# A change to a kernel

A Trainium2 kernel in raw Bass. Each change is traced through the code before it is run; then its result is given, and at the end why.

## The inputs

The reference program's inputs, by name, type and shape:

~~~text
x: float32 [16, 48, 48, 96]
L0_conv_in_proj_w: float32 [384, 96]
L0_conv_conv_w: float32 [3, 3, 1, 192]
L0_conv_conv_b: float32 [192]
L0_conv_x_proj_w: float32 [4, 38, 192]
L0_conv_dt_proj_w: float32 [4, 192, 6]
L0_conv_dt_proj_b: float32 [4, 192]
L0_conv_A_log: float32 [4, 192, 16]
L0_conv_Ds: float32 [4, 192]
L0_conv_out_proj_w: float32 [96, 192]
L0_conv_e1_w: float32 [384, 192]
L0_conv_e1_b: float32 [384]
L0_conv_bn1_g: float32 [384]
L0_conv_bn1_b: float32 [384]
L0_conv_bn1_m: float32 [384]
L0_conv_bn1_v: float32 [384]
L0_conv_e2_w: float32 [3, 3, 1, 384]
L0_conv_e2_b: float32 [384]
L0_conv_bn2_g: float32 [384]
L0_conv_bn2_b: float32 [384]
L0_conv_bn2_m: float32 [384]
L0_conv_bn2_v: float32 [384]
L0_conv_e3_w: float32 [96, 384]
L0_conv_e3_b: float32 [96]
L0_conv_se1_w: float32 [48, 96]
L0_conv_se1_b: float32 [48]
L0_conv_se2_w: float32 [96, 48]
L0_conv_se2_b: float32 [96]
L0_ffn_W1: float32 [384, 96]
L0_ffn_b1: float32 [384]
L0_ffn_W2: float32 [96, 384]
L0_ffn_b2: float32 [96]
L1_conv_in_proj_w: float32 [384, 96]
L1_conv_conv_w: float32 [192, 1, 3, 3]
L1_conv_conv_b: float32 [192]
L1_conv_x_proj_w: float32 [4, 38, 192]
L1_conv_dt_proj_w: float32 [4, 192, 6]
L1_conv_dt_proj_b: float32 [4, 192]
L1_conv_A_logs: float32 [768, 16]
L1_conv_Ds: float32 [768]
L1_conv_out_norm_g: float32 [192]
L1_conv_out_norm_b: float32 [192]
L1_conv_out_proj_w: float32 [96, 192]
L1_ffn_W1: float32 [384, 96]
L1_ffn_b1: float32 [384]
L1_ffn_W2: float32 [96, 384]
L1_ffn_b2: float32 [96]
~~~

## The kernel

This version passes the check below. Parts that the changes do not touch are left out, as marked.

~~~python
from contextlib import ExitStack
import numpy as np
import concourse.bass as bass
from concourse import mybir
ALU = mybir.AluOpType
ACT = mybir.ActivationFunctionType
AX = mybir.AxisListType
F32 = mybir.dt.float32
BF16 = mybir.dt.bfloat16
F16 = mybir.dt.float16
FP8 = mybir.dt.float8e5
P = 128
NB, H, W, DM = 16, 48, 48, 96
L = H * W
TT = L // P
DIN, NS, DR = 192, 16, 6
DB = DIN - P
HID = 4 * DM
KT = HID // P
CH = 768
NC = L // CH
HALF = L // 2
SEG = 384
SEGROWS = SEG // W
PADW = W + 2
PAD = PADW * PADW
BANK = 512
NIT = NS * NC
NST = 6
PAIRS = 2
XP1 = 3 * 2 * NS + 2 * DR
XP2 = 3 * 2 * NS
COMMON = [("w_in", 448), ("w_xp1", PAIRS * 3 * XP1), ("w_xp2", PAIRS * 3 * XP2), ("w_dt", PAIRS * 3 * P),
          ("b_dt", NST), ("A_log", NST * NS), ("Ds", NST), ("conv_w", 18), ("conv_b", 2), ("w_out", 2 * DM),
          ("w1", HID), ("b1", KT), ("w2", KT * DM), ("b2", DM)]
ONLY0 = [("e1", 2 * HID), ("bn1", 5 * KT), ("e2", KT * 9), ("bn2", 5 * KT), ("e3", KT * DM), ("e3_b", 1),
         ("e3_row", DM), ("se1", DM // 2), ("se1_b", 1), ("se2", DM), ("se2_row", DM)]
ONLY1 = [("ng", 2), ("nb", 2)]
def columns(layer):
    at, out = 0, {}
    for name, n in COMMON + (ONLY0 if layer == 0 else ONLY1):
        out[name] = (at, n)
        at += n
    return out, at
COLS = [columns(0), columns(1)]
WCOLS = max(COLS[0][1], COLS[1][1])
PER = {
    "x_loaded": 16, "out_stored": 16,
    "in_mean": 1, "in_scaled": 1, "in_centered": 1, "in_squared": 1, "in_var": 1, "in_vareps": 1, "in_sd": 1,
    "in_rstd": 1, "in_normed": 1,
    "ff_mean": 1, "ff_scaled": 1, "ff_centered": 1, "ff_squared": 1, "ff_var": 1, "ff_vareps": 1, "ff_sd": 1,
    "ff_rstd": 1, "ff_normed": 1,
    "unit_full": (37, 35),
    "xT_ready": 2, "pad_cleared": 1, "pad_filled": 4, "conv_tap": 9, "u_ready": 6,
    "st_hi": 8, "st_rest": 8, "st_mid": 8, "st_ready": 8,
    "pre_ready": 18, "pre_taken": 18, "sp_clamped": 18, "sp_exp": 18, "sp_ln": 18, "sp_sum": 18, "sp_w": 18,
    "sp_log1p": 18, "delta_ready": 18, "du_ready": 18,
    "c_bcast": 576, "b_bcast": 288, "c_copied": 576, "da_ready": 288, "dbu_ready": 288, "scanned": 288,
    "hc_ready": 288, "y_summed": 288, "y_full": 6, "y_taken": 6,
    "sz_ready": 4, "y_shifted": 1, "y_merged": 2, "gated": (2, 4),
    "t1_cleared": (1, 0), "t1_ready": (6, 0), "e2_tap": (27, 0), "t2_ready": (3, 0),
    "se_full": (4, 1), "se_mean": (1, 0), "se_hidden": (1, 0), "se_spread": (1, 0), "se_pre": (1, 0),
    "se_row": (1, 0), "e3_scaled": (2, 0), "x_biased": (1, 0),
    "mu_taken": (0, 4), "y_squared": (0, 2), "yvar_eps": (0, 1), "yvar_sd": (0, 1), "yvar_rstd": (0, 1),
    "o_scaled": (0, 4), "x1_ready": (2, 4), "o_done": (0, 4),
    "xq_wide": 1, "xqT_ready": 1, "f_q16": 6, "f_b16": 6, "h_ready": 6, "y_q16": 2, "y_b16": 1, "o_ready": 1,
    "w_loaded": 0, "const_loaded": 0, "A_exp": 0, "bn_eps": 0, "bn_sd": 0, "bn_step": 0, "w_rounded": 0, "setup_done": 0, "passed": 0,
}
def per(name, layer):
    k = PER[name]
    return k[layer] if isinstance(k, tuple) else k
def metaformer(nc, x, wpacks, consts_f, consts_b, mid, out):
    ctx = ExitStack()
    with ctx:
        sem = {n: ctx.enter_context(nc.semaphore(n)) for n in PER}
        def sb(name, shape, dt=F32):
            return ctx.enter_context(nc.sbuf_tensor(name, shape, dt))
        wp = sb("wp", [P, WCOLS])
        cf = sb("consts", [P, 2 * P])
        ident, mean_w = cf[:, 0:P], cf[:, P:2 * P]
        cb = sb("consts_b", [P, 2 * NS * P + P], BF16)
        sel = cb[0:96, 0:2 * NS * P]
        ident_b = cb[:, 2 * NS * P:]
        diag = sb("diag", [P, 9, P])
        An = sb("An", [P, NST * NS])
        Dsum = sb("Dsum", [P, 3])
        w1q8 = sb("w1q8", [P, HID], FP8)
        w2q8 = sb("w2q8", [P, KT * DM], FP8)
        w1q = sb("w1q", [P, HID], BF16)
        w2q = sb("w2q", [P, KT, DM], BF16)
        b1q8 = sb("b1q8", [P, KT], FP8)
        b2q8 = sb("b2q8", [P, DM], FP8)
        b1q = sb("b1q", [P, KT])
        b2q = sb("b2q", [P, DM])
        fold = sb("fold", [P, 2, 2, KT])
        folded = sb("folded", [P, 2, KT])
        wgb = sb("wgb", [P, 2, 2, DM])
        small = sb("small", [P, 6 * TT])
        se = sb("se", [P, 16])
        se_b = sb("se_b", [P, P])
        se_row = sb("se_row", [P, DM])
        XTOK, XT = 0, TT * DM
        U = XT + L
        Y = U + 3 * L
        DD = Y + 3 * L
        ST = DD + 4 * L
        SC = ST + 2 * L
        arena = sb("arena", [P, SC + 12 * CH])
        def view(at, n, dt=F32, rows=(0, P)):
            k = n * {F32: 4, BF16: 2, F16: 2, FP8: 1}[dt] // 4
            a = arena[rows[0]:rows[1], at:at + k]
            return a if dt == F32 else a.bitcast(dt)
        xtok = view(XTOK, TT * DM).rearrange("p (i d) -> p i d", d=DM)
        xT = view(XT, L, rows=(0, DM))
        u = [view(U + j * L, L) for j in range(3)]
        yacc = [view(Y + j * L, L) for j in range(3)]
        delta = [view(DD + k * L, L) for k in range(2)]
        du = [view(DD + (2 + k) * L, L) for k in range(2)]
        stacks = [[view(ST + p * L + k * (L // 2), L, BF16) for k in range(2)] for p in range(PAIRS)]
        dts = [view(ST + p * L, L, rows=(96, 96 + 2 * DR)) for p in range(PAIRS)]
        dA = [view(SC + k * CH, CH) for k in range(2)]
        dBu = [view(SC + (2 + k) * CH, CH) for k in range(2)]
        hs = [view(SC + (4 + k) * CH, CH) for k in range(2)]
        Csb = [view(SC + (6 + k) * CH, CH) for k in range(2)]
        hC = [view(SC + (8 + k) * CH, CH) for k in range(3)]
        sptmp = view(SC + 11 * CH, CH)
        xc = view(SC, TT * DM).rearrange("p (i d) -> p i d", d=DM)
        sq = view(SC + TT * DM, TT * DM).rearrange("p (i d) -> p i d", d=DM)
        pad = [view(DD + k * PAD, PAD).rearrange("p (r c) -> p r c", c=PADW) for k in range(2)]
        conv = view(Y, L)
        rest = [view(DD + 3 * L + k * HALF, HALF) for k in range(2)]
        sz = [view(ST + k * L, L) for k in range(2)]
        yshift = view(DD, L, rows=(0, DB))
        yg = [yacc[0], yacc[1][0:DB, :]]
        t1 = [view(DD + k * PAD, PAD).rearrange("p (r c) -> p r c", c=PADW) for k in range(KT)]
        t2 = u
        e3s = view(SC + 5000, KT * DM).rearrange("p (k d) -> p k d", d=DM)
        e3bias = view(SC + 5300, DM)
        ysq = [view(DD, L), view(DD + L, L, rows=(0, DB))]
        xq8 = view(SC + 2 * TT * DM, TT * DM, FP8).rearrange("p (i d) -> p i d", d=DM)
        xqb = view(SC + 2 * TT * DM + TT * DM // 4, TT * DM, BF16).rearrange("p (i d) -> p i d", d=DM)
        xqT = view(XT, L, BF16, rows=(0, DM))
        f16 = [view(DD + k * (HALF // 2), HALF, F16) for k in range(6)]
        h8 = [view(DD + 3 * HALF + k * (L // 4), L, FP8) for k in range(KT)]
        y16 = view(DD + 3 * HALF + KT * (L // 4), TT * DM, F16).rearrange("p (i d) -> p i d", d=DM)
        xout = view(SC + 7000, TT * DM).rearrange("p (i d) -> p i d", d=DM)
        ps = ctx.enter_context(nc.psum_tensor("ps", [P, 8 * BANK], F32))
        Y_AT, B_AT, C_AT = 0, 5 * BANK, 7 * BANK
        SMALL_AT = 6 * BANK
        def region(k):
            return (k % 2) * 3 * BANK
        def segs(k, rows=(0, P)):
            return ps[rows[0]:rows[1], region(k):region(k) + 3 * BANK].rearrange(
                "p (g x) -> p g x", x=BANK)[:, :, 0:SEG]
        def tok(k, dt=F32):
            return [ps[:, region(k) + g * BANK:region(k) + g * BANK + n * DM].rearrange(
                "p (i d) -> p i d", d=DM) for g, n in ((0, 5), (1, 4))]
        pair_b = ps[:, B_AT:B_AT + 2 * BANK].rearrange("p (g x) -> p g x", x=BANK)[:, :, 0:SEG]
        ps_c = ps[:, C_AT:C_AT + SEG]
        def halves(a):
            return a.rearrange("p (g x) -> p g x", x=SEG)
        block = ctx.enter_context(nc.Block())
        class At:
            layer, image = 0, 0
        def v(name, n):
            k = per(name, At.layer)
            base = 0 if At.layer == 0 else NB * per(name, 0)
            return At.image * k + (base + n)
        def wcol(name):
            at, n = COLS[At.layer][0][name]
            return wp[:, at:at + n]
        def hold(eng):
            eng.sem_inc(sem["passed"], 1)
        def images(eng, body):
            for layer in range(2):
                At.layer = layer
                At.image = 0
                setup(eng, layer)
                with eng.Fori(0, NB) as image:
                    At.image = image
                    body(layer)
        EPS_IN, EPS_FF, EPS_Y, EPS_BN = 1e-6, 1e-5, 1e-5, 1e-5
        SETUP = {}
        def setup(eng, layer):
            name = SETUP["engine"]
            if name == "sync":
                if layer == 1:
                    eng.wait_ge(sem["out_stored"], 16 * NB)
                eng.dma_start(wp[:, 0:COLS[layer][1]], wpacks[layer]).then_inc(sem["w_loaded"], 16)
                if layer == 0:
                    eng.dma_start(cf[:, :], consts_f).then_inc(sem["const_loaded"], 16)
                    eng.dma_start(cb[:, :], consts_b).then_inc(sem["const_loaded"], 16)
                return
            if name == "scalar":
                eng.wait_ge(sem["w_loaded"], 16 * (layer + 1))
                eng.activation(An[:, :], wcol("A_log"), ACT.Exp).then_inc(sem["A_exp"], 1)
                if layer == 0:
                    eng.wait_ge(sem["bn_eps"], 1)
                    eng.activation(folded[:, :, :], folded[:, :, :], ACT.Sqrt).then_inc(sem["bn_sd"], 1)
            if name == "vector":
                setup_vector(eng, layer)
            eng.wait_ge(sem["setup_done"], layer + 1)
            if name == "tensor":
                eng.wait_ge(sem["const_loaded"], 32)
        def setup_vector(dve, layer):
            dve.wait_ge(sem["w_loaded"], 16 * (layer + 1))
            dve.wait_ge(sem["const_loaded"], 32)
            dve.tensor_tensor(Dsum[:, :], wcol("Ds")[:, 0:3], wcol("Ds")[:, 3:6], ALU.add)
            for tap in range(9):
                dve.tensor_scalar(diag[:, tap, :], ident, wcol("conv_w")[:, 9 + tap:10 + tap], None, ALU.mult)
            dve.tensor_copy(w1q8[:, :], wcol("w1"), saturate=False)
            dve.tensor_copy(w2q8[:, :], wcol("w2"), saturate=False)
            dve.tensor_copy(b1q8[:, :], wcol("b1"), saturate=False)
            dve.tensor_copy(b2q8[:, :], wcol("b2"), saturate=False).then_inc(sem["w_rounded"], 1)
            dve.wait_ge(sem["w_rounded"], layer + 1)
            dve.tensor_copy(w1q[:, :], w1q8[:, :])
            dve.tensor_copy(w2q[:, :, :].rearrange("p k d -> p (k d)"), w2q8[:, :])
            dve.tensor_copy(b1q[:, :], b1q8[:, :])
            dve.tensor_copy(b2q[:, :], b2q8[:, :])
            if layer == 0:
                bn = [wcol(f"bn{k}").rearrange("p (q k) -> p q k", k=KT) for k in (1, 2)]
                for k in range(2):
                    i = dve.tensor_scalar(folded[:, k, :], bn[k][:, 4, :], EPS_BN, None, ALU.add)
                i.then_inc(sem["bn_eps"], 1)
                dve.wait_ge(sem["bn_sd"], 1)
                dve.reciprocal(folded[:, :, :], folded[:, :, :]).then_inc(sem["bn_step"], 1)
                dve.wait_ge(sem["bn_step"], 1)
                for k in range(2):
                    dve.tensor_tensor(fold[:, k, 0, :], folded[:, k, :], bn[k][:, 1, :], ALU.mult)
                    i = dve.tensor_tensor(fold[:, k, 1, :], bn[k][:, 0, :], bn[k][:, 3, :], ALU.subtract)
                i.then_inc(sem["bn_step"], 1)
                dve.wait_ge(sem["bn_step"], 2)
                for k in range(2):
                    i = dve.tensor_tensor(fold[:, k, 1, :], fold[:, k, 1, :], fold[:, k, 0, :], ALU.mult)
                i.then_inc(sem["bn_step"], 1)
                dve.wait_ge(sem["bn_step"], 3)
                for k in range(2):
                    dve.tensor_tensor(fold[:, k, 1, :], fold[:, k, 1, :], bn[k][:, 2, :], ALU.add)
            else:
                w_out = wcol("w_out").rearrange("p (k d) -> p k d", d=DM)
                for q, name in enumerate(("ng", "nb")):
                    for k in range(2):
                        dve.tensor_scalar(wgb[:, q, k, :], w_out[:, k, :], wcol(name)[:, k:k + 1], None, ALU.mult)
            dve.wait_ge(sem["A_exp"], layer + 1)
            dve.tensor_scalar(An[:, :], An[:, :], -1.0, None, ALU.mult).then_inc(sem["setup_done"], 1)
        @block.sync
        def _(sp):
            SETUP["engine"] = "sync"
            def body(layer):
                src, dst = (x, mid) if layer == 0 else (mid, out)
                sp.wait_ge(sem["o_ready"], v("o_ready", 0))
                hold(sp)
                sp.wait_ge(sem["out_stored"], v("out_stored", 0))
                hold(sp)
                sp.dma_start(xtok, src[image_at(), :, :, :]).then_inc(sem["x_loaded"], 16)
                sp.wait_ge(sem["o_ready"], v("o_ready", 1))
                hold(sp)
                sp.dma_start(dst[image_at(), :, :, :], xout).then_inc(sem["out_stored"], 16)
            def image_at():
                return At.image
            images(sp, body)
            sp.wait_ge(sem["out_stored"], 16 * 2 * NB)
        MEAN, VAR, SD = small[:, 0:TT], small[:, TT:2 * TT], small[:, 2 * TT:3 * TT]
        RSTD = small[:, 3 * TT:4 * TT]
        VARE = small[:, 4 * TT:5 * TT]
        MEANS = small[:, 5 * TT:6 * TT]
        def wide(stat):
            return stat.unsqueeze(2).to_broadcast([P, TT, DM])
        def ln_vector(dve, k, eps, target, **cast):
            dve.tensor_reduce(MEAN, xtok, AX.X, ALU.add).then_inc(sem[k + "_mean"], 1)
            dve.wait_ge(sem[k + "_mean"], v(k + "_mean", 1))
            dve.tensor_scalar(MEANS, MEAN, 1.0 / DM, None, ALU.mult).then_inc(sem[k + "_scaled"], 1)
            dve.wait_ge(sem[k + "_scaled"], v(k + "_scaled", 1))
            dve.tensor_tensor(xc, xtok, wide(MEANS), ALU.subtract).then_inc(sem[k + "_centered"], 1)
            dve.wait_ge(sem[k + "_squared"], v(k + "_squared", 1))
            dve.tensor_reduce(VAR, sq, AX.X, ALU.add).then_inc(sem[k + "_var"], 1)
            dve.wait_ge(sem[k + "_var"], v(k + "_var", 1))
            dve.tensor_scalar(VARE, VAR, 1.0 / DM, eps, ALU.mult, ALU.add).then_inc(sem[k + "_vareps"], 1)
            dve.wait_ge(sem[k + "_sd"], v(k + "_sd", 1))
            dve.reciprocal(RSTD, SD).then_inc(sem[k + "_rstd"], 1)
            dve.wait_ge(sem[k + "_rstd"], v(k + "_rstd", 1))
            hold(dve)
            dve.tensor_tensor(target, xc, wide(RSTD), ALU.mult, **cast).then_inc(sem[k + "_normed"], 1)
        def ln_scalar(act, k):
            act.wait_ge(sem[k + "_centered"], v(k + "_centered", 1))
            act.activation(sq, xc, ACT.Square).then_inc(sem[k + "_squared"], 1)
            act.wait_ge(sem[k + "_vareps"], v(k + "_vareps", 1))
            act.activation(SD, VARE, ACT.Sqrt).then_inc(sem[k + "_sd"], 1)
        def chunks(pair):
            return list(range(NC)) if pair == 0 else list(range(NC))[::-1]
        def cuts(at):
            out, c = [], 0
            while c < CH:
                n = min(CH - c, BANK - (at + c) % BANK)
                out.append((c, n))
                c += n
            return out
        U_XT, U_IN, U_CONV, U_XP, U_Z, U_TAIL = 0, 2, 6, 8, 16, 20
        U_E1, U_OUT0 = 20, 26
        U_MU, U_OUT1 = 20, 22
        U_Q = (28, 26)
        @block.tensor
        def _(pe):
            SETUP["engine"] = "tensor"
            def claim(k):
                if k >= 2:
                    name, n = released(k - 2)
                    pe.wait_ge(sem[name], v(name, n))
            def released(k):
                q = U_Q[At.layer]
                for first, end, name, n in [
                        (U_XT, U_IN, "xT_ready", 1), (U_IN, U_CONV, "pad_filled", 1), (U_CONV, U_XP, "u_ready", 2),
                        (U_XP, U_Z, "st_rest", 1), (U_Z, U_TAIL, "sz_ready", 1),
                        (q, q + 1, "xqT_ready", 1), (q + 1, q + 7, "f_q16", 1), (q + 7, q + 9, "y_q16", 1)]:
                    if first <= k < end:
                        return name, n * (k - first + 1)
                if At.layer == 0:
                    return ("t1_ready", k - U_E1 + 1) if k < U_OUT0 else ("x1_ready", k - U_OUT0 + 1)
                if k < U_OUT1:
                    return "mu_taken", 2 * (k - U_MU + 1)
                return (("o_scaled", "o_done")[(k - U_OUT1) % 2], 2 * ((k - U_OUT1) // 2) + 2)
            def front(layer):
                pe.wait_ge(sem["o_ready"], v("o_ready", 0))
                pe.wait_ge(sem["in_normed"], v("in_normed", 1))
                for k in range(2):
                    claim(U_XT + k)
                    for i in range(9):
                        mm = pe.transpose(ps[0:DM, region(k) + i * P:region(k) + (i + 1) * P], xc[:, 9 * k + i, :], ident)
                    mm.then_inc(sem["unit_full"], 1)
                pe.wait_ge(sem["xT_ready"], v("xT_ready", 2))
                in_proj(U_IN, (0, P))
                for k in range(2):
                    claim(U_CONV + k)
                    pe.wait_ge(sem["pad_filled"], v("pad_filled", 4))
                    for g in range(3):
                        r = (3 * k + g) * SEGROWS
                        for tap in range(9):
                            dy, dx = tap // 3, tap % 3
                            mm = pe.matmul(segs(U_CONV + k)[:, g, :], diag[:, tap, :],
                                           pad[1][:, r + dy:r + dy + SEGROWS, dx:dx + W], start=(tap == 0), stop=(tap == 8))
                    mm.then_inc(sem["unit_full"], 1)
                pe.wait_ge(sem["u_ready"], v("u_ready", 6))
                for p in range(PAIRS):
                    for h in range(2):
                        for s, (name, m) in enumerate((("w_xp1", XP1), ("w_xp2", XP2))):
                            k = U_XP + 4 * p + 2 * h + s
                            claim(k)
                            w = wcol(name).rearrange("p (a t m) -> p a t m", a=PAIRS, t=3)
                            for g in range(3):
                                for j in range(3):
                                    mm = pe.matmul(segs(k, (0, m))[:, g, :], w[:, p, j, :],
                                                   u[j][:, h * HALF + g * SEG:h * HALF + (g + 1) * SEG],
                                                   start=(j == 0), stop=(j == 2))
                            mm.then_inc(sem["unit_full"], 1)
            def in_proj(first, starts):
                for t, c in enumerate(starts):
                    m = P if first == U_IN or t == 0 else DB
                    for h in range(2):
                        k = first + 2 * t + h
                        claim(k)
                        for g in range(3):
                            mm = pe.matmul(segs(k, (0, m))[:, g, :], wcol("w_in")[0:DM, c:c + m],
                                           xT[:, h * HALF + g * SEG:h * HALF + (g + 1) * SEG], start=True, stop=True)
                        mm.then_inc(sem["unit_full"], 1)
            def pre_delta(s):
                p, j = s // 3, s % 3
                w = wcol("w_dt").rearrange("p (a t m) -> p a t m", a=PAIRS, t=3)
                pe.wait_ge(sem["st_ready"], v("st_ready", 8))
                pe.wait_ge(sem["dbu_ready"], v("dbu_ready", NIT * s))
                for c in range(NC):
                    pe.wait_ge(sem["pre_taken"], v("pre_taken", 3 * s + c))
                    for g in range(2):
                        mm = pe.matmul(pair_b[:, g, :], w[96:96 + 2 * DR, p, j, :],
                                       dts[p][:, c * CH + g * SEG:c * CH + (g + 1) * SEG], start=True, stop=True)
                    mm.then_inc(sem["pre_ready"], 1)
            def spread(o, stack, j, n, at):
                return pe.matmul(o, sel[:, bass.ds(n * (2 * P) + j * DB, P)], stack[0:96, at:at + SEG], start=True, stop=True)
            def add_state(s, it, c, first, last):
                order = chunks(s // 3)
                for a, m in cuts(Y_AT + c * CH):
                    lo = c * CH + a
                    other = lo % BANK != 0 and order.index(c) > order.index(c - 1)
                    if lo % BANK == 0 and m < BANK and c + 1 < NC:
                        other = order.index(c) > order.index(c + 1)
                    mm = pe.matmul(ps[:, Y_AT + lo:Y_AT + lo + m], ident, hC[it % 3][:, a:a + m],
                                   start=first and not other, stop=last, skip_group_check=True)
                return mm
            def scan(s):
                p, j = s // 3, s % 3
                def step(n, c, it, add):
                    pe.wait_ge(sem["c_copied"], v("c_copied", 0) + it * 2)
                    spread(ps_c, stacks[p][1], j, n, c * CH).then_inc(sem["c_bcast"], 1)
                    pe.wait_ge(sem["dbu_ready"], v("dbu_ready", 0) + it)
                    spread(pair_b[:, 0, :], stacks[p][0], j, n, c * CH)
                    spread(pair_b[:, 1, :], stacks[p][0], j, n, c * CH + SEG).then_inc(sem["b_bcast"], 1)
                    if add is not None:
                        add()
                    pe.wait_ge(sem["c_copied"], v("c_copied", 0) + (it * 2 + 1))
                    spread(ps_c, stacks[p][1], j, n, c * CH + SEG).then_inc(sem["c_bcast"], 1)
                def take(it, c, k, first, last):
                    pe.wait_ge(sem["hc_ready"], v("hc_ready", 0) + (it + 1))
                    add_state(s, k, c, first, last).then_inc(sem["y_summed"], 1)
                base = NIT * s
                order = chunks(p)
                pe.wait_ge(sem["pre_taken"], v("pre_taken", 3 * s + 3))
                for k, c in enumerate(order):
                    step(0, c, base + k, None)
                pe.wait_ge(sem["y_taken"], v("y_taken", s))
                for k, c in enumerate(order):
                    step(1, c, base + 3 + k, lambda: take(base + k, c, k, True, False))
                with pe.Fori(1, NS // 2) as m:
                    for q in range(2):
                        for k, c in enumerate(order):
# ... lines 414 to 512 left out
            def body(layer):
                front(layer)
                for s in range(NST):
                    pre_delta(s)
                    scan(s)
                tail(layer)
            images(pe, body)
        @block.scalar
        def _(act):
            SETUP["engine"] = "scalar"
            def full(k):
                act.wait_ge(sem["unit_full"], v("unit_full", k + 1))
            def rows_of(k):
                return slice(k * (H // 2), (k + 1) * (H // 2))
# ... lines 527 to 572 left out
            def softplus(s):
                dl, e = delta[s % 2], du[s % 2]
                for c in range(NC):
                    cols = slice(c * CH, (c + 1) * CH)
                    n = 3 * s + c
                    act.wait_ge(sem["sp_clamped"], v("sp_clamped", n + 1))
                    act.activation(e[:, cols], e[:, cols], ACT.Exp).then_inc(sem["sp_exp"], 1)
                    act.wait_ge(sem["sp_exp"], v("sp_exp", n + 1))
                    act.wait_ge(sem["delta_ready"], v("delta_ready", n))
                    act.activation(sptmp, e[:, cols], ACT.Ln, bias=1.0).then_inc(sem["sp_ln"], 1)
            def scan(s):
# ... lines 584 to 587 left out
                def step(m, q, k, c, it, first):
                    i2 = (3 * q + k) % 2
                    def copy_c(g):
                        act.wait_ge(sem["c_bcast"], v("c_bcast", 0) + (it * 2 + (g + 1)))
                        act.copy(Csb[i2][:, g * SEG:(g + 1) * SEG], ps_c).then_inc(sem["c_copied"], 1)
# ... lines 593 to 598 left out
                    act.activation(dA[i2], dl[:, c * CH:(c + 1) * CH], ACT.Exp,
                                   scale=An[:, bass.ds(m * 2 + (s * NS + q), 1)]).then_inc(sem["da_ready"], 1)
                    copy_c(1)
                def pair_of_states(m, first):
                    for q in range(2):
                        for k, c in enumerate(chunks(p)):
                            step(m, q, k, c, m * 6 + (base + 3 * q + k), first)
                pair_of_states(0, True)
                with act.Fori(1, NS // 2) as m:
                    pair_of_states(m, False)
            def tail(layer):
# ... lines 610 to 668 left out
            def body(layer):
                front(layer)
                nc.scalar.preload_act_table_set("natural_log_exp_and_others")
                for s in range(NST):
                    softplus(s)
                    scan(s)
                tail(layer)
            images(act, body)
        @block.vector
        def _(dve):
            SETUP["engine"] = "vector"
            def full(k):
                dve.wait_ge(sem["unit_full"], v("unit_full", k + 1))
            def front(layer):
                dve.wait_ge(sem["o_ready"], v("o_ready", 0))
                dve.wait_ge(sem["x_loaded"], v("x_loaded", 16))
# ... lines 685 to 702 left out
            def depthwise(img, w, acc, name, n):
                o = acc.rearrange("p (r c) -> p r c", c=W)
                for tap in range(9):
                    dy, dx = tap // 3, tap % 3
                    src = img[:, dy:dy + H, dx:dx + W]
                    if tap == 0:
                        i = dve.tensor_scalar(o, src, w[:, 0:1], None, ALU.mult)
                    else:
                        dve.wait_ge(sem[name], v(name, n + tap))
                        i = dve.scalar_tensor_tensor(out=o, in0=src, scalar=w[:, tap:tap + 1], in1=o, op0=ALU.mult, op1=ALU.add)
                    i.then_inc(sem[name], 1)
# ... lines 714 to 735 left out
            def scan(s):
# ... lines 737 to 756 left out
                def pair_of_states(m, first):
                    for q in range(2):
                        for k, c in enumerate(chunks(p)):
                            step(q, k, c, v("b_bcast", 0) + (m * 6 + (base + 3 * q + k)), first)
                pair_of_states(0, True)
                with dve.Fori(1, NS // 2) as m:
                    pair_of_states(m, False)
            def take_y(s):
                p, j = s // 3, s % 3
                dve.wait_ge(sem["y_summed"], v("y_summed", NIT * (s + 1)))
                if p == 0:
                    i = dve.scalar_tensor_tensor(out=yacc[j], in0=u[j], scalar=Dsum[:, j:j + 1], in1=ps[:, Y_AT:Y_AT + L],
                                                 op0=ALU.mult, op1=ALU.add)
                else:
                    i = dve.tensor_tensor(yacc[j], yacc[j], ps[:, Y_AT:Y_AT + L], ALU.add)
                i.then_inc(sem["y_taken"], 1)
            def tail(layer):
                dve.wait_ge(sem["y_taken"], v("y_taken", 6))
                dve.tensor_tensor(yacc[0].rearrange("p (r c) -> p r c", c=W), yacc[0].rearrange("p (r c) -> p r c", c=W),
                                  yacc[2].rearrange("p (c r) -> p r c", r=H), ALU.add).then_inc(sem["y_merged"], 1)
                dve.wait_ge(sem["y_shifted"], v("y_shifted", 1))
                dve.tensor_tensor(yg[1], yg[1], yshift, ALU.add).then_inc(sem["y_merged"], 1)
                dve.wait_ge(sem["y_merged"], v("y_merged", 2))
                if layer == 0:
                    branch()
                else:
                    norm()
                ln_vector(dve, "ff", EPS_FF, xq8, saturate=False)
                for n in range(6):
                    cols = slice((n % 2) * HALF, (n % 2 + 1) * HALF)
                    dve.wait_ge(sem["f_q16"], v("f_q16", n + 1))
                    dve.tensor_scalar(f16[n], f16[n], b1q[:, n // 2:n // 2 + 1], None, ALU.add).then_inc(sem["f_b16"], 1)
                    dve.wait_ge(sem["f_b16"], v("f_b16", n + 1))
                    hold(dve)
                    dve.tensor_scalar(h8[n // 2][:, cols], f16[n], 0.0, None, ALU.max, saturate=False).then_inc(sem["h_ready"], 1)
                dve.wait_ge(sem["y_q16"], v("y_q16", 2))
                dve.tensor_tensor(y16, y16, b2q[:, :].unsqueeze(1).to_broadcast([P, TT, DM]), ALU.add).then_inc(sem["y_b16"], 1)
                dve.wait_ge(sem["y_b16"], v("y_b16", 1))
                dve.tensor_tensor(xout, xtok, y16, ALU.add).then_inc(sem["o_ready"], 1)
            def branch():
                dve.wait_ge(sem["sz_ready"], v("sz_ready", 4))
                for t in range(2):
                    dve.tensor_tensor(yg[t], yg[t], sz[t][0:(P, DB)[t], :], ALU.mult).then_inc(sem["gated"], 1)
                for t in range(KT):
                    dve.wait_ge(sem["t1_ready"], v("t1_ready", 2 * t + 2))
                    depthwise(t1[t], wcol("e2")[:, 9 * t:9 * t + 9], t2[t], "e2_tap", 9 * t)
                dve.wait_ge(sem["se_hidden"], v("se_hidden", 1))
                dve.tensor_copy(se_b[0:DM // 2, :], se[0:DM // 2, 5:6].to_broadcast([DM // 2, P])).then_inc(sem["se_spread"], 1)
                dve.wait_ge(sem["se_full"], v("se_full", 4))
                dve.tensor_tensor(se_row[:, :], ps[:, SMALL_AT + 16:SMALL_AT + 16 + DM], wcol("se2_row"), ALU.add)\
                    .then_inc(sem["se_pre"], 1)
                dve.wait_ge(sem["se_row"], v("se_row", 1))
                dve.tensor_tensor(e3s, wcol("e3").rearrange("p (k d) -> p k d", d=DM),
                                  se_row[:, :].unsqueeze(1).to_broadcast([P, KT, DM]), ALU.mult).then_inc(sem["e3_scaled"], 1)
                dve.tensor_tensor(e3bias, wcol("e3_row"), se_row[:, :], ALU.mult).then_inc(sem["e3_scaled"], 1)
                dve.wait_ge(sem["e3_scaled"], v("e3_scaled", 2))
                dve.tensor_tensor(xtok, xtok, e3bias.unsqueeze(1).to_broadcast([P, TT, DM]), ALU.add)\
                    .then_inc(sem["x_biased"], 1)
                dve.wait_ge(sem["x_biased"], v("x_biased", 1))
                for h in range(2):
                    full(U_OUT0 + h)
                    for o, n, g in ((9 * h, 5, 0), (9 * h + 5, 4, 1)):
                        i = dve.tensor_tensor(xtok[:, o:o + n, :], tok(U_OUT0 + h)[g], xtok[:, o:o + n, :], ALU.add)
                    i.then_inc(sem["x1_ready"], 1)
                dve.wait_ge(sem["x1_ready"], v("x1_ready", 2))
            def norm():
                for h in range(2):
                    k = U_MU + h
                    full(k)
                    for t, m in ((0, P), (1, DB)):
                        o = yg[t][:, h * HALF:(h + 1) * HALF].rearrange("p (g x) -> p g x", g=3)
                        dve.tensor_tensor(o, o, segs(k, (0, m)), ALU.subtract).then_inc(sem["mu_taken"], 1)
                dve.wait_ge(sem["sz_ready"], v("sz_ready", 4))
                dve.wait_ge(sem["y_squared"], v("y_squared", 2))
                for t in range(2):
                    dve.tensor_tensor(yg[t], yg[t], sz[t][0:(P, DB)[t], :], ALU.mult).then_inc(sem["gated"], 2)
                dve.wait_ge(sem["se_full"], v("se_full", 1))
                dve.tensor_scalar(VARE, ps[:, SMALL_AT:SMALL_AT + TT], EPS_Y, None, ALU.add).then_inc(sem["yvar_eps"], 1)
                dve.wait_ge(sem["yvar_sd"], v("yvar_sd", 1))
                dve.reciprocal(RSTD, SD).then_inc(sem["yvar_rstd"], 1)
                dve.wait_ge(sem["yvar_rstd"], v("yvar_rstd", 1))
                for h in range(2):
                    ka, kb = U_OUT1 + 2 * h, U_OUT1 + 2 * h + 1
                    full(ka)
                    parts = ((9 * h, 5, 0), (9 * h + 5, 4, 1))
                    for o, n, g in parts:
                        r = RSTD[:, o:o + n].unsqueeze(2).to_broadcast([P, n, DM])
                        dve.tensor_tensor(xout[:, o:o + n, :], tok(ka)[g], r, ALU.mult).then_inc(sem["o_scaled"], 1)
                    full(kb)
                    dve.wait_ge(sem["o_scaled"], v("o_scaled", 2 * h + 2))
                    for o, n, g in parts:
                        dve.tensor_tensor(xout[:, o:o + n, :], tok(kb)[g], xout[:, o:o + n, :], ALU.add)\
                            .then_inc(sem["o_done"], 1)
                    dve.wait_ge(sem["o_done"], v("o_done", 2 * h + 2))
                    for o, n, g in parts:
                        dve.tensor_tensor(xtok[:, o:o + n, :], xtok[:, o:o + n, :], xout[:, o:o + n, :], ALU.add)\
                            .then_inc(sem["x1_ready"], 1)
                dve.wait_ge(sem["x1_ready"], v("x1_ready", 4))
            def body(layer):
                front(layer)
                for s in range(NST):
                    softplus(s)
                    scan(s)
                    take_y(s)
                tail(layer)
            images(dve, body)
        @block.gpsimd
        def _(pool):
            SETUP["engine"] = "gpsimd"
            def scan(s):
                base = NIT * s
                def step(q, k, it, first):
                    i2 = (3 * q + k) % 2
                    if not (first and s == 0 and q == 0):
                        pool.wait_ge(sem["y_summed"], v("y_summed", 0) + (it + (1 - 3)))
                    pool.wait_ge(sem["c_copied"], v("c_copied", 0) + (it * 2 + 2))
                    pool.wait_ge(sem["scanned"], v("scanned", 0) + (it + 1))
                    pool.tensor_tensor(hC[k], hs[i2], Csb[i2], ALU.mult).then_inc(sem["hc_ready"], 1)
                def pair_of_states(m, first):
                    for q in range(2):
                        for k in range(NC):
                            step(q, k, m * 6 + (base + 3 * q + k), first)
                pair_of_states(0, True)
                with pool.Fori(1, NS // 2) as m:
                    pair_of_states(m, False)
            def softplus(s):
                e = du[s % 2]
                for c in range(NC):
                    n = 3 * s + c
                    pool.wait_ge(sem["sp_ln"], v("sp_ln", n + 1))
                    pool.tensor_tensor(sptmp, sptmp, e[:, c * CH:(c + 1) * CH], ALU.add).then_inc(sem["sp_sum"], 1)
            def body(layer):
                pool.wait_ge(sem["o_ready"], v("o_ready", 0))
                hold(pool)
                pool.memset(arena[:, DD:DD + 2 * PAD], 0.0).then_inc(sem["pad_cleared"], 1)
                for s in range(NST):
                    softplus(s)
                    scan(s)
                if layer == 0:
                    pool.wait_ge(sem["gated"], v("gated", 2))
                    hold(pool)
                    pool.memset(arena[:, DD:DD + KT * PAD], 0.0).then_inc(sem["t1_cleared"], 1)
            images(pool, body)
def _rows(a, n=P):
    out = np.zeros((n,) + a.shape[1:], a.dtype)
    out[:a.shape[0]] = a
    return out
def _tiles(a):
    return np.stack([a[:P], np.concatenate([a[P:], a[P:]])], axis=1)
def _dir_tiles(a):
    out = []
    for p in range(PAIRS):
        ka, kb = a[2 * p], a[2 * p + 1]
        out += [ka[:P], np.concatenate([ka[P:], kb[P:]]), kb[:P]]
    return np.stack(out, axis=1)
def _cols(a):
    return a.reshape(KT, P).T
def _pack(layer, g):
    f = np.float32
    w_in = g("in_proj_w").T
    w_in = np.concatenate([w_in[:, :DIN], w_in[:, P:DIN], w_in[:, DIN:]], axis=1)
    xw = g("x_proj_w")
    w1 = np.zeros((P, PAIRS, 3, XP1), f)
    w2 = np.zeros((P, PAIRS, 3, XP2), f)
    dt = np.zeros((P, PAIRS, 3, P), f)
    dw = g("dt_proj_w")
    for p in range(PAIRS):
        for h in range(2):
            k = 2 * p + h
            d, b, c = xw[k, :DR].T, xw[k, DR:DR + NS].T, xw[k, DR + NS:].T
            whole, half = (0, 2)[h], slice(h * DB, (h + 1) * DB)
            for w, m in ((w1, b), (w2, c)):
                for part in range(3):
                    cols = slice(part * 2 * NS + h * NS, part * 2 * NS + (h + 1) * NS)
                    w[:, p, whole, cols] = m[:P]
                    w[half, p, 1, cols] = m[P:]
            cols = slice(XP2 + h * DR, XP2 + (h + 1) * DR)
            w1[:, p, whole, cols] = d[:P]
            w1[half, p, 1, cols] = d[P:]
            rows = slice(96 + h * DR, 96 + (h + 1) * DR)
            dt[rows, p, whole, :] = dw[k, :P].T
            dt[rows, p, 1, half] = dw[k, P:].T
    conv = g("conv_w")
    conv = conv.reshape(9, DIN).T if layer == 0 else conv.reshape(DIN, 9)
    A = g("A_log" if layer == 0 else "A_logs").reshape(4, DIN, NS)
    parts = {
        "w_in": w_in, "w_xp1": w1, "w_xp2": w2, "w_dt": dt, "b_dt": _dir_tiles(g("dt_proj_b")), "A_log": _dir_tiles(A),
        "Ds": _dir_tiles(g("Ds").reshape(4, DIN)), "conv_w": _tiles(conv), "conv_b": _tiles(g("conv_b")),
        "w_out": _tiles(g("out_proj_w").T), "w1": g("W1").T, "b1": _cols(g("b1")),
        "w2": g("W2").T.reshape(KT, P, DM).transpose(1, 0, 2), "b2": np.tile(g("b2"), (P, 1)),
    }
    if layer == 0:
        bn = lambda k: np.stack([_cols(g(n)) for n in (f"e{k}_b", f"bn{k}_g", f"bn{k}_b", f"bn{k}_m", f"bn{k}_v")], axis=1)
        parts |= {
            "e1": _tiles(g("e1_w").T), "bn1": bn(1), "e2": g("e2_w").reshape(9, KT, P).transpose(2, 1, 0), "bn2": bn(2),
            "e3": g("e3_w").T.reshape(KT, P, DM).transpose(1, 0, 2), "e3_b": g("e3_b")[:, None],
            "e3_row": np.tile(g("e3_b"), (P, 1)), "se1": g("se1_w").T, "se1_b": g("se1_b")[:, None],
            "se2": g("se2_w").T, "se2_row": np.tile(g("se2_b"), (P, 1)),
        }
    else:
        parts |= {"ng": _tiles(g("out_norm_g")), "nb": _tiles(g("out_norm_b"))}
    out = np.zeros((P, COLS[layer][1]), f)
    for name, (at, n) in COLS[layer][0].items():
        a = parts[name].reshape(parts[name].shape[0], -1)
        out[:a.shape[0], at:at + n] = a
    return out
def _constants():
    import ml_dtypes
    cf = np.concatenate([np.eye(P), np.full((P, P), 1.0 / DIN)], axis=1).astype(np.float32)
    sel = np.zeros((P, NS, 2, P))
    for part in range(3):
        for h in range(2):
            for n in range(NS):
                sel[(2 * part + h) * NS + n, n, h, :] = 1.0
    cb = np.concatenate([sel.reshape(P, -1), np.eye(P)], axis=1).astype(ml_dtypes.bfloat16)
    return cf, cb
def kernel(**inputs):
    import concourse.bacc as _bacc
    from concourse.bass_utils import run_bass_kernel_spmd as _run
    def getter(layer):
        def g(name):
            key = f"L{layer}_ffn_{name}" if name in ("W1", "b1", "W2", "b2") else f"L{layer}_conv_{name}"
            return np.asarray(inputs[key])
        return g
    cf, cb = _constants()
    arrays = {"x": np.ascontiguousarray(inputs["x"]), "w0": _pack(0, getter(0)), "w1": _pack(1, getter(1)), "cf": cf, "cb": cb}
    nc = _bacc.Bacc("TRN2", target_bir_lowering=False, num_devices=1)
    ap = {n: nc.dram_tensor(n, a.shape, mybir.dt.from_np(a.dtype), kind="ExternalInput").ap() for n, a in arrays.items()}
    mid = nc.dram_tensor("mid", (NB, P, TT, DM), F32, kind="Internal").ap()
    out = nc.dram_tensor("out", (NB, H, W, DM), F32, kind="ExternalOutput").ap()
    by_position = lambda a: a.rearrange("b h w d -> b (h w) d").rearrange("b (p i) d -> b p i d", i=TT)
    metaformer(nc, by_position(ap["x"]), [ap["w0"], ap["w1"]], ap["cf"], ap["cb"], mid, by_position(out))
    r = _run(nc, [arrays], core_ids=[0])
    return r.results[0]["out"]
~~~

## The check

Each version is built for the chip and then run in the instruction-level simulator with its race detector on. The run must end, and the outputs must be finite and agree with the reference within bounds. A version can fail by a data race, a semaphore race, a deadlock, NaN or inf, wrong values, a read of memory that it has not written, or a refusal by the build. The simulator fills memory that was never written with NaN and refuses most reads of bytes that still belong to an earlier tile.

## Change 1, to the kernel above

~~~diff
--- before.py
+++ after.py
@@ -189,8 +189,7 @@
                 eng.dma_start(wp[:, 0:COLS[layer][1]], wpacks[layer]).then_inc(sem["w_loaded"], 16)
                 if layer == 0:
                     eng.dma_start(cf[:, :], consts_f).then_inc(sem["const_loaded"], 16)
-                    eng.dma_start(cb[:, :], consts_b).then_inc(sem["const_loaded"], 16)
-                return
+                    eng.dma_start(arena[:, 0:2 * NS * P + P], consts_b).then_inc(sem["const_loaded"], 16)
             if name == "scalar":
                 eng.wait_ge(sem["w_loaded"], 16 * (layer + 1))
                 eng.activation(An[:, :], wcol("A_log"), ACT.Exp).then_inc(sem["A_exp"], 1)
@@ -205,6 +204,8 @@
         def setup_vector(dve, layer):
             dve.wait_ge(sem["w_loaded"], 16 * (layer + 1))
             dve.wait_ge(sem["const_loaded"], 32)
+            if layer == 0:
+                dve.tensor_copy(cb[:, :], arena[:, 0:2 * NS * P + P])
             dve.tensor_tensor(Dsum[:, :], wcol("Ds")[:, 0:3], wcol("Ds")[:, 3:6], ALU.add)
             for tap in range(9):
                 dve.tensor_scalar(diag[:, tap, :], ident, wcol("conv_w")[:, 9 + tap:10 + tap], None, ALU.mult)
@@ -961,14 +962,13 @@
         out[:a.shape[0], at:at + n] = a
     return out
 def _constants():
-    import ml_dtypes
     cf = np.concatenate([np.eye(P), np.full((P, P), 1.0 / DIN)], axis=1).astype(np.float32)
     sel = np.zeros((P, NS, 2, P))
     for part in range(3):
         for h in range(2):
             for n in range(NS):
                 sel[(2 * part + h) * NS + n, n, h, :] = 1.0
-    cb = np.concatenate([sel.reshape(P, -1), np.eye(P)], axis=1).astype(ml_dtypes.bfloat16)
+    cb = np.concatenate([sel.reshape(P, -1), np.eye(P)], axis=1).astype(np.float32)
     return cf, cb
 def kernel(**inputs):
     import concourse.bacc as _bacc
~~~

### Trace

1. The hunks, in order.
 - Hunk 1, sync setup: the `consts_b` DMA now lands in `arena[:, 0:2 * NS * P + P]` instead of `cb`. The `return` goes, so the sync engine reaches the tail of `setup`.
 - Hunk 2, `setup_vector`: at layer 0 a new `dve.tensor_copy(cb[:, :], arena[:, 0:2 * NS * P + P])` follows the `const_loaded` wait.
 - Hunk 3, `_constants`: the host array becomes float32 and the `ml_dtypes` import goes.

2. Shapes and types. 2·16·128 + 128 = 4224 columns. `sel.reshape(P, -1)` gives 4096 and `np.eye(P)` gives 128, so `consts_b` is [128, 4224]. Its DRAM dtype comes from `mybir.dt.from_np(a.dtype)`, now F32, and `arena` is F32. Does the DMA cast? No, both sides are F32. The Trainium skill's DMA page ties casting to the GpSimd path, so a DMA from sync into the BF16 `cb` would have been the problem; the staging avoids it. A row run is 16,896 bytes, one run on each of 128 partitions, far from the descriptor limit.

3. Bounds and space. XT = 18·96 = 1728, U = 1728 + 2304 = 4032, Y = 4032 + 6912 = 10944. The staging covers `xtok` (0..1727), `xT` (1728..4031) and the first 192 columns of `u[0]`. The arena reaches past SC, so the access is inside. No tile is added.

4. The copy. `cb` is 4224 BF16 columns and the source is 4224 F32 columns, both SBUF, 128 partitions from partition 0, with no overlap between separate tensors. VectorE converts on such a copy. The values are 0 and 1, exact in bf16, so `sel` and `ident_b` hold the same bytes as before.

5. Has the data landed before the copy reads it? `const_loaded` receives two DMAs of 16. The copy comes after `dve.wait_ge(sem["const_loaded"], 32)`. Since 32 is the whole total, a mix of partial increments cannot meet it. Every staged column has been written.

6. Do readers of `cb` see the copy? It carries no increment of its own. PE reads `sel` through `spread` after `eng.wait_ge(sem["setup_done"], layer + 1)`. That increment is on the last DVE instruction, `tensor_scalar(An, ...)`, later in the same queue; the skill describes VectorE as strict FIFO and says a held-back pipeline flush separates its ops, but warns that this is no visibility fence for a direct same-engine read. Between the copy and that increment DVE also waits on its own `w_rounded` ≥ 1, `bn_step` and `A_exp`, with many instructions between, and no DVE setup line reads `cb`. PE's access is thus covered by a later completion.

7. The central suspicion: can the first image load overwrite the staging while DVE still reads it? In `body`, sync waits `o_ready` ≥ 0 and `out_stored` ≥ 0 for layer 0, image 0, which hold nothing back. Then it issues `sp.dma_start(xtok, ...)` into columns 0..1727. With the old `return`, that would race with the copy. Now sync falls through: the scalar and vector branches are skipped, and it executes `eng.wait_ge(sem["setup_done"], 1)` before the Fori. So the load starts after DVE's last setup instruction. That line closes it.

8. Other writers of columns 0..4223. The scalar and vector engines write `xT` and `u` in their bodies, after setup. GpSimd's first memset is at DD = 10944 + 6912 = 17856, outside, and also after `setup_done`. PE does not write SBUF. `wp`, `cf` and `diag` are separate tensors.

9. Does the new sync wait close a cycle?
 - Layer 0: `setup_done` = 1 needs `w_loaded` 16 and `const_loaded` 32, issued by sync before it waits, plus `bn_sd` and `A_exp` from scalar, which itself needs `w_loaded` and `bn_eps`. Nothing needs `x_loaded`.
 - Layer 1: sync waits `out_stored` ≥ 256 (its own stores, all 16 images), issues the `wp` load, then waits `setup_done` ≥ 2. DVE and scalar get `w_loaded` 32, and `A_exp` 2 follows. No image DMA is needed there either, so no cycle.

10. Could the wait for 1 be met by another increment? `setup_done` gets two, both from DVE. The second needs `w_loaded` 32, which sync issues only after its layer 0 stores, hence after its first wait. There is no semaphore race.

11. Layer 1 leaves `cb` alone: both the DMA and the copy are under `layer == 0`, so the constants persist. Removing `ml_dtypes` leaves no use of that name in the printed code. Parts of branch bodies are left out, but no unprinted line runs before `setup_done` in a body.

12. Weighing: the riskiest new access is the DVE read of `arena` columns that `xtok` reuses, ordered by the sync engine's newly reached `setup_done` wait. Types, bounds, initialisation and waits all close. The forecast is a pass, at the price of a later first load.

Verdict before the run: it passes the check (chance of passing: 93 in 100).

### Result

The version passed the check.

## Why change 1 passed

A near version failed with a data race:

~~~text
RaceCondition: Single-core race (core 0)
WRITE(arena) without proper synchronization with prior op WRITE(arena) that updates const_loaded to 32, but this WRITE only waited on const_loaded >= 0. Both are SDMA packets (numbered per (queue, engine) ring, over the whole run, in the order their producers registered them): prior is packets on HWDGE queue of SP (qSPDynamicHW) engines 0,1,2,3,4,5,6,7,8,9,10,11,12,13,14,15 (#2 on engine 0); current is packets on HWDGE queue of SP (qSPDynamicHW) engines 0,1,2,3,4,5,6,7,8,9,10,11,12,13,14,15 (#3 on engine 0): same ring (engine 0), but no packet from #2 up to (not including) #3 carries DMB or WB [cut]
[cut]
~~~

From that version to this one:

~~~diff
--- before.py
+++ after.py
@@ -191,5 +191,4 @@
                     eng.dma_start(cf[:, :], consts_f).then_inc(sem["const_loaded"], 16)
                     eng.dma_start(arena[:, 0:2 * NS * P + P], consts_b).then_inc(sem["const_loaded"], 16)
-                return
             if name == "scalar":
                 eng.wait_ge(sem["w_loaded"], 16 * (layer + 1))
~~~

The risk is the new staging area. `consts_b` now lands in columns 0 to 4223 of `arena`, and the first image load into `xtok` writes columns 0 to 1727. In layer 0, image 0, sync's body waits on `o_ready` and `out_stored` reduce to 0, so they hold nothing back.

What keeps it right is that sync, without the `return`, reaches `eng.wait_ge(sem["setup_done"], layer + 1)`. DVE posts that increment on its last setup instruction, after `dve.wait_ge(sem["const_loaded"], 32)` and after the copy into `cb`. The load therefore follows both the staging DMA's landing and the copy's read.

The near version kept the `return`. Its message reports a WRITE of `arena` that waited only on `const_loaded >= 0`, against the WRITE that brings `const_loaded` to 32, on one SP ring. The pair is likely the `consts_b` load and the first `xtok` load.

The rule is from the Trainium skill's DMA page, and the message agrees: the same queue or engine does not order two DMAs; a wait on the first one's completion does. The kernel before the change also had the `return`, but there `consts_b` went to `cb`, which no image load writes.

On a chip. No chip run of this version is shown, and a pass in the simulator leaves that open.

The trace in hindsight. Step 7 decided it: the removed `return` lets sync reach the `setup_done` wait before the load. It described the old danger as a race with DVE's copy; the message reports the earlier write-write pair of two DMAs. Steps 5 and 7 together close that pair too, since `setup_done` follows DVE's wait for 32. Step 8's writers of `xT` and `u` rest partly on left-out lines, though the setup order printed in `images` is enough. The pass settles step 9's doubt about a cycle, in the simulator. A race of the load with the copy's read alone was not run.

To carry over. When a constant is staged in a buffer that a later DMA reuses, check that the engine issuing that DMA itself waits, directly or through another engine's increment, for both the staging load and its reader; sharing a queue gives the writes of the two DMAs no order.
